# Reordering the start-up phase: weight loads, gather waits, first-block maxima and second-layer weight preparation

A Trainium2 kernel in raw Bass, reviewed for correctness before it was run.

## The reference

~~~python
import numpy as np
import jax
import jax.numpy as jnp
def _softmax(x, axis=-1):
    return jax.nn.softmax(x, axis=axis)
def _gelu(x):
    return jax.nn.gelu(x, approximate=True)
def _silu(x):
    return jax.nn.silu(x)
def _sigmoid(x):
    return jax.nn.sigmoid(x)
def _layernorm(x, axis=-1, eps=1e-05):
    m = jnp.mean(x, axis=axis, keepdims=True)
    v = jnp.var(x, axis=axis, keepdims=True)
    return (x - m) / jnp.sqrt(v + eps)
def _scatter_add(tgt, idx, src, axis=0):
    return tgt.at[idx].add(src)
def _segment_sum(src, seg, n):
    return jax.ops.segment_sum(src, seg, n)
kernel_name = 'mk_adaln_ffn_d1_seqx_r4_644fcb'
def setup_inputs(seed: int=0):
    np.random.seed(seed)
    _w = jnp.asarray
    def _rec_inputs():
        import jax
        import jax.numpy as jnp
        _rk = jax.random.key(seed)
        x = -7.109e-05 + 0.9999 * jax.random.normal(jax.random.fold_in(_rk, 1), (128, 64, 512), jnp.float32)
        _lenS = 64 - jax.random.randint(jax.random.fold_in(_rk, 7), (128,), 0, max(1, 64 // 4) + 1, jnp.int32)
        _lenS2 = 64 - jax.random.randint(jax.random.fold_in(_rk, 8), (128,), 0, max(1, 64 // 4) + 1, jnp.int32)
        itok_B_1_198 = jax.random.randint(jax.random.fold_in(_rk, 11), (128,), 1, 199, jnp.int32)
        return (x, itok_B_1_198)
    x, itok_B_1_198 = _rec_inputs()
    def _L0_cond_setup():
        import jax, jax.numpy as jnp
        import numpy as np
        B, C, T = (128, 64, 512)
        S, D = (200, 64)
        key = jax.random.key(seed)
        k1, k2, k3 = jax.random.split(key, 3)
        x = jax.random.normal(k1, (B, C, T), dtype=jnp.float32)
        conditions = jax.random.randint(k2, (B,), 0, S, dtype=jnp.int64)
        weights = jax.random.normal(k3, (S, C, D), dtype=jnp.float32) / jnp.sqrt(jnp.float32(C))
        return {'x': x, 'conditions': conditions, 'weights': weights}
    _L0_cond_all = _L0_cond_setup()
    _L0_cond_in = {k: v for k, v in _L0_cond_all.items() if k in ('weights',)}
    del _L0_cond_all
    def _L0_ffn_setup():
        import jax, jax.numpy as jnp
        import numpy as np
        THRESHOLD = 0.05
        ACT_BITS = 4
        QMAX = 2 ** (ACT_BITS - 1) - 1
        EPS = 1e-08
        def ternarize(W, threshold):
            absW = jnp.abs(W)
            delta = threshold * jnp.max(absW)
            mask = absW > delta
            n = jnp.maximum(jnp.sum(mask), 1)
            alpha = jnp.sum(jnp.where(mask, absW, 0.0)) / n
            Wt = alpha * jnp.sign(W) * mask
            return W + jax.lax.stop_gradient(Wt - W)
        def ternary_linear(x, W, b, threshold=THRESHOLD):
            Wq = ternarize(W, threshold)
            return jnp.einsum('bsd,hd->bsh', x, Wq) + b
        def fp4_activation(x):
            scale = jnp.max(jnp.abs(x)) / QMAX + EPS
            q = jnp.clip(jnp.round(x / scale), -QMAX, QMAX) * scale
            return x + jax.lax.stop_gradient(q - x)
        key = jax.random.key(seed)
        k1, k2, k3, k4, k5 = jax.random.split(key, 5)
        B, S, D, H = (2, 1024, 512, 2048)
        x = jax.random.normal(k1, (B, S, D), dtype=jnp.float32)
        W1 = jax.random.normal(k2, (H, D), dtype=jnp.float32) * (1.0 / np.sqrt(D))
        b1 = jax.random.normal(k3, (H,), dtype=jnp.float32) * 0.02
        W2 = jax.random.normal(k4, (D, H), dtype=jnp.float32) * (1.0 / np.sqrt(H))
        b2 = jax.random.normal(k5, (D,), dtype=jnp.float32) * 0.02
        return {'x': x, 'W1': W1, 'b1': b1, 'W2': W2, 'b2': b2}
    _L0_ffn_all = _L0_ffn_setup()
    _L0_ffn_in = {k: v for k, v in _L0_ffn_all.items() if k in ('W1', 'b1', 'W2', 'b2')}
    del _L0_ffn_all
    return {'x': x, 'itok_B_1_198': itok_B_1_198, 'L0_cond_weights': _L0_cond_in['weights'], 'L0_ffn_W1': _L0_ffn_in['W1'], 'L0_ffn_b1': _L0_ffn_in['b1'], 'L0_ffn_W2': _L0_ffn_in['W2'], 'L0_ffn_b2': _L0_ffn_in['b2']}
def reference(x, itok_B_1_198, L0_cond_weights, L0_ffn_W1, L0_ffn_b1, L0_ffn_W2, L0_ffn_b2):
    import jax
    import jax.numpy as jnp
    def _L0_cond_ref(x, conditions, weights):
        import jax, jax.numpy as jnp
        import numpy as np
        B, C, T = (128, 64, 512)
        S, D = (200, 64)
        w = weights[conditions]
        return jnp.einsum('bct,bcd->bdt', x, w)
    def _L0_ffn_ref(x, W1, b1, W2, b2):
        import jax, jax.numpy as jnp
        import numpy as np
        THRESHOLD = 0.05
        ACT_BITS = 4
        QMAX = 2 ** (ACT_BITS - 1) - 1
        EPS = 1e-08
        def ternarize(W, threshold):
            absW = jnp.abs(W)
            delta = threshold * jnp.max(absW)
            mask = absW > delta
            n = jnp.maximum(jnp.sum(mask), 1)
            alpha = jnp.sum(jnp.where(mask, absW, 0.0)) / n
            Wt = alpha * jnp.sign(W) * mask
            return W + jax.lax.stop_gradient(Wt - W)
        def ternary_linear(x, W, b, threshold=THRESHOLD):
            Wq = ternarize(W, threshold)
            return jnp.einsum('bsd,hd->bsh', x, Wq) + b
        def fp4_activation(x):
            scale = jnp.max(jnp.abs(x)) / QMAX + EPS
            q = jnp.clip(jnp.round(x / scale), -QMAX, QMAX) * scale
            return x + jax.lax.stop_gradient(q - x)
        h = ternary_linear(x, W1, b1)
        h = jax.nn.gelu(h, approximate=False)
        y = ternary_linear(h, W2, b2)
        return fp4_activation(y)
    x = x + _L0_ffn_ref(_L0_cond_ref(x, itok_B_1_198, L0_cond_weights), L0_ffn_W1, L0_ffn_b1, L0_ffn_W2, L0_ffn_b2)
    return x
_drawn_inputs = setup_inputs
def setup_inputs(seed=0):
    import zlib
    import numpy as np
    out = dict(_drawn_inputs(seed))
    spreads = {}
    factors = {}
    for name, (base, spread) in spreads.items():
        noise = np.random.default_rng([zlib.crc32(name.encode()), seed]).standard_normal(out[name].shape)
        drawn = base * np.exp(spread * noise) if base else spread * noise
        out[name] = jnp.asarray(drawn.astype(out[name].dtype))
    for name, factor in factors.items():
        out[name] = (out[name] * factor).astype(out[name].dtype)
    return out
~~~

## The kernel before

This version passed the check below.

~~~python
import concourse.bass as bass
from concourse import mybir
from concourse.alu_op_type import AluOpType as ALU
from contextlib import ExitStack
FP32 = mybir.dt.float32
FP16 = mybir.dt.float16
I32 = mybir.dt.int32
ACT = mybir.ActivationFunctionType
AX = mybir.AxisListType
RMAX = bass.bass_isa.ReduceOp.max
RADD = bass.bass_isa.ReduceOp.add
P = 128
def build(nc, x, cond, wcond, W1, b1, W2, b2, out):
    B, C, T = x.shape
    S = wcond.shape[0]
    H = W1.shape[0]
    ROWS = B * C
    R = 512
    NB = ROWS // R
    RT = R // P
    KT = T // P
    HT = H // P
    WCH = 4
    HC = HT // WCH
    THRESHOLD, QMAX, EPS = 0.05, 7.0, 1e-8
    TOP = float(2 ** 14)
    TINY = float(2.0 ** -100)
    EXPONENT = 0x7F800000
    MAGIC = 1.5 * 2 ** 23
    HB = 4
    BB = R // C
    HALF = BB // 2
    DIRECT = 2
    x_v = x.rearrange("b c t -> (b c) t").rearrange("(n p) t -> p n t", p=P)
    x_cbt = x.rearrange("b c t -> c b t")
    out_v = out.rearrange("b c t -> (b c) t").rearrange("(n p) t -> p n t", p=P)
    w_rows = wcond.rearrange("s c d -> (s c) d")
    W1_v = W1.rearrange("(j p) t -> p j t", p=P)
    W2_v = W2.rearrange("(n p) h -> p n h", p=P)
    ctx = ExitStack()
    with ctx:
        def sb(name, shape, dt):
            return ctx.enter_context(nc.sbuf_tensor(name, shape, dt))
        def pb(name, shape, dt):
            return ctx.enter_context(nc.psum_tensor(name, shape, dt))
        def sem(name):
            return ctx.enter_context(nc.semaphore(name))
        NY = NB - 2
        y = sb("y", [P, NY, RT, T], FP32)
        yx = sb("yx", [P, RT, T], FP32)
        yc = sb("yc", [P, RT, T], FP32)
        wts = sb("wts", [P, 2 * KT * H + 2 * HT * R], FP16)
        T1T = wts[:, 0:KT * H].rearrange("p (k h) -> p k h", k=KT)
        T2T = wts[:, KT * H:2 * KT * H].rearrange("p (j n) -> p j n", j=HT)
        hsp = wts[:, 2 * KT * H:].rearrange("p (a j r) -> p a j r", a=2, j=HT)
        g = sb("g", [P, HB, R], FP32)
        xs = sb("xs", [P, BB, T], FP16)
        b2b = sb("b2b", [P, T], FP32)
        wg = sb("wg", [P, BB, C], FP32)
        ws = sb("ws", [P, 2, BB, C], FP16)
        condb = sb("condb", [P, B], I32)
        idx = sb("idx", [P, B], I32)
        ids = sb("ids", [P, BB], I32)
        ident = sb("ident", [P, P], FP16)
        nident = sb("nident", [P, P], FP16)
        idf = sb("idf", [HT, HT], FP32)
        ones = sb("ones", [P, P], FP16)
        b1r = sb("b1r", [HT, P], FP32)
        b1t = sb("b1t", [P, HT], FP32)
        st = sb("st", [P, 96], FP32)
        ymax = sb("ymax", [P, NB * RT], FP32)
        def y_of(b):
            return y[:, b, :, :] if b < NY else (yx, yc)[b - NY][:, :, :]
        xd = yx[:, :, :]
        csp = yc[:, :, :].bitcast(FP16).rearrange("p r t -> p (r t)")\
            .rearrange("p (a k r) -> p a k r", a=2, k=KT)
        def f16(ap):
            return ap.bitcast(FP16).rearrange("p s r t -> p (s r t)")
        w1abs = y[:, 0:4, :, :].rearrange("p s r t -> p (s r) t")
        w1s = y[:, 4:8, :, :].rearrange("p s r t -> p (s r) t")
        w2s = y[:, 8:12, :, :].rearrange("p s r t -> p (s r t)").rearrange("p (n h) -> p n h", n=RT)
        pos1 = f16(y[:, 12:14, :, :]).rearrange("p (j t) -> p j t", j=HT)
        neg1 = hsp[:, 0, :, :]
        pos2 = f16(y[:, 0:2, :, :]).rearrange("p (n h) -> p n h", n=RT)
        neg2 = f16(y[:, 2:4, :, :]).rearrange("p (n h) -> p n h", n=RT)
        dump_v = y[:, 12, :, :].rearrange("p r t -> p (r t)")
        dump_a = y[:, 13, :, :].rearrange("p r t -> p (r t)")
        xdirect = [hsp[:, 1, :, :].rearrange("p j r -> p (j r)").bitcast(FP32)[0:C, :],
                   y[0:C, 4:6, :, :].rearrange("p s r t -> p (s r t)")]
        xdirect = [a.rearrange("p (b t) -> p b t", b=BB) for a in xdirect]
        cf = g[:, :, :]
        flat = [T1T.rearrange("p k h -> p (k h)")[:, 0:2 * RT * T].bitcast(FP32),
                T1T.rearrange("p k h -> p (k h)")[:, 2 * RT * T:4 * RT * T].bitcast(FP32),
                g[:, :, :].rearrange("p j r -> p (j r)"),
                xs[:, :, :].rearrange("p b t -> p (b t)").bitcast(FP32)]
        EARLY = len(flat)
        rest = wts[:, KT * H:].bitcast(FP32)
        flat += [rest[:, i * RT * T:(i + 1) * RT * T] for i in range(6)]
        xtail = [a.rearrange("p (r t) -> p r t", r=RT) for a in flat]
        XS = len(xtail)
        idt = xs[:, 0, 0:2 * B].bitcast(I32)
        slots = iter(range(96))
        def stat(n=1):
            s = [next(slots) for _ in range(n)]
            return st[:, s[0]:s[0] + n]
        wm1, wm2 = stat(WCH), stat(WCH)
        mx1, mx1r = stat(2), stat(2)
        mx2, mx2r = stat(), stat()
        dl1, nd1, dl2, nd2 = stat(), stat(), stat(), stat()
        rs1, rs1s, rs1r = stat(WCH), stat(), stat()
        n1, n1c, sm1, alpha1, alpha1p = stat(), stat(), stat(), stat(), stat()
        sp2, sn2 = stat(RT), stat(RT)
        sp2s, sn2s, ss2, ss2r = stat(), stat(), stat(), stat()
        sm2 = stat()
        xw, xwr, bxw, pxw, rxw, sxw = (stat(2) for _ in range(6))
        cinv = stat(2)
        n2, n2c, alpha2 = stat(), stat(), stat()
        pm, ms, mr = stat(KT), stat(2), stat(2)
        bc, pc, rc, s_c = stat(), stat(), stat(), stat()
        bh, bh2, ph, rh, s_h = stat(), stat(), stat(), stat(), stat()
        ascale, yscale = stat(), stat()
        ym, ymr, qs, qi = stat(), stat(), stat(), stat()
        magp, magn, zero, first_gelu = stat(), stat(), stat(), stat()
        psH = pb("psH", [P, HB, R], FP32)
        psC = pb("psC", [P, KT, HALF * C], FP32)
        psY = pb("psY", [P, 2, T], FP32)
        psN = psC[:, :, :].rearrange("p k r -> p (k r)").rearrange("p (i n) -> p i n", i=2)
        cond_loaded, b1_loaded, b2_loaded = sem("cond_loaded"), sem("b1_loaded"), sem("b2_loaded")
        w1_loaded = [sem(f"w1_loaded{c}") for c in range(WCH)]
        w2_loaded = [sem(f"w2_loaded{c}") for c in range(RT)]
        w_gathered = sem("w_gathered")
        pool_waited = sem("pool_waited")
        pool_step, consts_made, ids_made = sem("pool_step"), sem("consts_made"), sem("ids_made")
        b1_turned, zero_made = sem("b1_turned"), sem("zero_made")
        b1_ready = sem("b1_ready")
        w1abs_made = sem("w1abs_made")
        relu_summed = sem("relu_summed")
        max1_part, max1_all = sem("max1_part"), sem("max1_all")
        max2_part, max2_all = sem("max2_part"), sem("max2_all")
        sum1_part, sum1_all = sem("sum1_part"), sem("sum1_all")
        sum2_part, sum2_all = sem("sum2_part"), sem("sum2_all")
        delta1_ready = sem("delta1_ready")
        t1_made, t2_made = sem("t1_made"), sem("t2_made")
        w_turned, w_stored = sem("w_turned"), sem("w_stored")
        n1_counted, n2_counted = sem("n1_counted"), sem("n2_counted")
        n_read = sem("n_read")
        xd_loaded, xdirect_loaded = sem("xd_loaded"), sem("xdirect_loaded")
        xw_part, xw_all, xscale_ready = sem("xw_part"), sem("xw_all"), sem("xscale_ready")
        xhi_made, x_split = sem("xhi_made"), sem("x_split")
        w2_summed = sem("w2_summed")
        c_made, c_copied = sem("c_made"), sem("c_copied")
        cmax_part, cmax_all = sem("cmax_part"), sem("cmax_all")
        cscale_ready, hscale_ready = sem("cscale_ready"), sem("hscale_ready")
        chi_made, c_split = sem("chi_made"), sem("c_split")
        h_summed, g_made, hhi_made, h_split = sem("h_summed"), sem("g_made"), sem("hhi_made"), sem("h_split")
        y_summed, y_stored, y_maxed = sem("y_summed"), sem("y_stored"), sem("y_maxed")
        dve_step = sem("dve_step")
        ymax_part, ymax_all, q_ready = sem("ymax_part"), sem("ymax_all"), sem("q_ready")
        xt_loaded = [sem(f"xt_loaded{s}") for s in range(XS)]
        q_rounded, q_clipped, q_whole, o_made = sem("q_rounded"), sem("q_clipped"), sem("q_whole"), sem("o_made")
        o_stored = sem("o_stored")
        block = ctx.enter_context(nc.Block())
        @block.sync
        def _(sp):
            def load_direct(b):
                sp.dma_start(xdirect[b], x_cbt[:, b * BB:(b + 1) * BB, :]).then_inc(xdirect_loaded, 16)
            def load_half(n, first_batch):
                for a in range(2):
                    sp.dma_start(xd[a * C:(a + 1) * C, :, :], x_cbt[:, bass.ds(first_batch, HALF), :])\
                        .then_inc(xd_loaded, 16)
            sp.dma_start(condb[:, :], cond.rearrange("(a b) -> a b", a=1).to_broadcast([P, B])).then_inc(cond_loaded, 16)
            for c in range(WCH):
                sp.dma_start(w1s[:, c * HC:(c + 1) * HC, :], W1_v[:, c * HC:(c + 1) * HC, :]).then_inc(w1_loaded[c], 16)
                if c == 0:
                    load_direct(0)
            for n in range(RT):
                sp.dma_start(w2s[:, n, :], W2_v[:, n, :]).then_inc(w2_loaded[n], 16)
            load_half(0, DIRECT * BB)
            sp.wait_ge(t1_made, WCH)
            sp.wait_ge(w1abs_made, WCH)
            load_direct(1)
            with sp.Fori(1, 2 * (NB - DIRECT)) as n:
                sp.wait_ge(x_split, n)
                load_half(n, n * HALF + DIRECT * BB)
            def load_tail(b):
                sp.dma_start(xtail[b % XS], x_v[:, b * RT:(b + 1) * RT, :]).then_inc(xt_loaded[b % XS], 16)
            sp.wait_ge(h_summed, NB * HT)
            sp.wait_ge(c_made, 2 * NB)
            for b in range(2):
                load_tail(b)
            sp.wait_ge(h_split, NB * HT)
            for b in range(2, EARLY):
                load_tail(b)
            sp.wait_ge(y_summed, NB * RT)
            for b in range(EARLY, XS):
                load_tail(b)
            for b in range(NB):
                sp.wait_ge(o_made, b + 1)
                sp.dma_start(out_v[:, b * RT:(b + 1) * RT, :], y_of(b)).then_inc(o_stored, 16)
                if b + XS < NB:
                    load_tail(b + XS)
            sp.wait_ge(o_stored, 16 * NB)
        @block.gpsimd
        def _(pool):
            steps = [0]
            def link(ins):
                steps[0] += 1
                ins.then_inc(pool_step, 1)
                pool.wait_ge(pool_step, steps[0])
            nc.gpsimd.iota(idx[0:C, :], [[0, B]], base=0, channel_multiplier=1)
            link(nc.gpsimd.iota(idx[C:P, :], [[0, B]], base=0, channel_multiplier=1))
            pool.wait_ge(cond_loaded, 16)
            link(nc.gpsimd.tensor_scalar(idt, condb[:, :], 0.0, float(S), ALU.is_lt, ALU.mult))
            link(nc.gpsimd.tensor_tensor(idt, idt, condb[:, :], ALU.add))
            link(nc.gpsimd.tensor_scalar(idt, idt, 0.0, float(S - 1), ALU.max, ALU.min))
            link(nc.gpsimd.tensor_scalar(idt, idt, float(C), None, ALU.mult))
            link(nc.gpsimd.tensor_tensor(idx[:, :], idx[:, :], idt, ALU.add))
            def gather(b, columns):
                nc.gpsimd.tensor_copy(ids[:, :], columns).then_inc(ids_made, 1)
                pool.wait_ge(ids_made, b + 1)
                pool.sem_inc(pool_waited, 1)
                for j in range(BB):
                    nc.gpsimd.indirect_dma_start(
                        out=wg[:, j, :], out_offset=None, in_=w_rows[:, :],
                        in_offset=bass.IndirectOffsetOnAxis(ap=ids[:, j:j + 1], axis=0)).then_inc(w_gathered, 16)
            gather(0, idx[:, 0:BB])
            nc.gpsimd.memset(ident[:, :], 0.0)
            nc.gpsimd.memset(nident[:, :], 0.0)
            nc.gpsimd.memset(idf[:, :], 0.0)
            link(nc.gpsimd.memset(ones[:, :], 1.0))
            for m, n, v in ((ident, P, 1.0), (nident, P, -1.0), (idf, HT, 1.0)):
                link(nc.gpsimd.affine_select(out=m[:, :], in_=m[:, :], compare_op=ALU.not_equal, fill=v,
                                             base=0, pattern=[[-1, n]], channel_multiplier=1))
            pool.sem_inc(consts_made, 1)
            def all_max(part, count, out_ap, in_ap, all_sem):
                pool.wait_ge(part, count)
                pool.sem_inc(pool_waited, 1)
                nc.gpsimd.partition_all_reduce(out_ap, in_ap, P, RMAX).then_inc(all_sem, 1)
            def all_max_c(b):
                all_max(cmax_part, b + 1, mr, ms, cmax_all)
            all_max(max1_part, 1, mx1r, mx1, max1_all)
            pool.wait_ge(c_made, 2)
            gather(1, idx[:, BB:2 * BB])
            all_max_c(0)
            pool.wait_ge(sum1_part, 1)
            nc.gpsimd.partition_all_reduce(rs1r, rs1s, P, RADD).then_inc(sum1_all, 1)
            all_max(max2_part, 1, mx2r, mx2, max2_all)
            pool.wait_ge(sum2_part, 1)
            nc.gpsimd.partition_all_reduce(ss2r, ss2, P, RADD).then_inc(sum2_all, 1)
            def block_step(i, columns):
                all_max_c(i + 1)
                gather(i + 2, columns)
                for h in range(2):
                    all_max(xw_part, 2 * i + 1 + h, xwr, xw, xw_all)
            block_step(0, idx[:, 2 * BB:3 * BB])
            with pool.Fori(1, NB - 2) as i:
                pool.wait_ge(x_split, 2 * i)
                block_step(i, idx[:, bass.ds((i + 2) * BB, BB)])
            all_max_c(NB - 1)
            pool.wait_ge(ymax_part, 1)
            nc.gpsimd.partition_all_reduce(ymr, ym, P, RMAX).then_inc(ymax_all, 1)
        @block.tensor
        def _(pe):
            def condition(b, half, direct=False):
                if direct:
                    pe.wait_ge(xdirect_loaded, 16 * b + 16)
                    pe.wait_ge(w_gathered, 16 * BB * (b + 1))
                else:
                    pe.wait_ge(x_split, 2 * (b - DIRECT) + half + 1)
                if not (isinstance(b, int) and b == 0 and half == 0):
                    pe.wait_ge(c_copied, 2 * b + half)
                for k in range(KT):
                    tk = slice(k * P, (k + 1) * P)
                    for j in range(HALF):
                        n = half * HALF + j
                        o = psC[:, k, j * C:(j + 1) * C]
                        if direct:
                            last = nc.tensor.matmul(o, xdirect[b][:, n, tk], wg[0:C, n, :], start=True, stop=True)
                        else:
                            for a in range(2):
                                last = nc.tensor.matmul(o, xs[:, n, tk], ws[:, a, n, :], start=(a == 0), stop=(a == 1))
                last.then_inc(c_made, 1)
            def first(b, j, wait_bank=True):
                if wait_bank:
                    pe.wait_ge(g_made, HT * b + j - HB + 1)
                for k in range(KT):
                    for a in range(2):
                        last = nc.tensor.matmul(psH[:, j % HB, :], T1T[:, k, j * P:(j + 1) * P], csp[:, a, k, :],
                                                start=(k == 0 and a == 0), stop=(k == KT - 1 and a == 1))
                last.then_inc(h_summed, 1)
            def second(b, r, wait_bank=True):
                if wait_bank:
                    pe.wait_ge(y_stored, RT * b + r - 1)
                for j in range(HT):
                    if r == 0:
                        pe.wait_ge(h_split, HT * b + j + 1)
                    for a in range(2):
                        last = nc.tensor.matmul(psY[:, r % 2, :], hsp[:, a, j, r * P:(r + 1) * P], T2T[:, j, :],
                                                start=(j == 0 and a == 0), stop=(j == HT - 1 and a == 1))
                last.then_inc(y_summed, 1)
            def count(bank, masks, ended, sem_ended, begun):
                for m in range(len(masks)):
                    last = nc.tensor.matmul(psN[:, bank, :], ones[:, :], masks[m], start=(begun and m == 0),
                                            stop=(ended and m == len(masks) - 1))
                if ended:
                    last.then_inc(sem_ended, 1)
            def turn(n, pieces):
                if n >= 2:
                    pe.wait_ge(w_stored, n - 1)
                for q, (pos, neg) in enumerate(pieces):
                    o = psY[:, n % 2, q * P:(q + 1) * P]
                    nc.tensor.matmul(o, pos, ident[:, :], start=True, stop=False)
                    last = nc.tensor.matmul(o, neg, nident[:, :], start=False, stop=True)
                last.then_inc(w_turned, 1)
            def turn1(j):
                pe.wait_ge(t1_made, j // HC + 1)
                tk = [slice(k * P, (k + 1) * P) for k in range(KT)]
                turn(j, [(pos1[:, j, t], neg1[:, j, t]) for t in tk])
            def turn2(j):
                pe.wait_ge(t2_made, j // HC + 1)
                h = slice(j * P, (j + 1) * P)
                turn(HT + j, [(pos2[:, n, h], neg2[:, n, h]) for n in range(RT)])
            def count1(c):
                pe.wait_ge(t1_made, c + 1)
                count(0, [m[:, j, :] for m in (pos1, neg1) for j in range(c * HC, (c + 1) * HC)],
                      c == WCH - 1, n1_counted, c == 0)
            def count2(c):
                pe.wait_ge(t2_made, c + 1)
                hc = slice(c * HC * P, (c + 1) * HC * P)
                count(1, [m[:, n, hc] for m in (pos2, neg2) for n in range(RT)], c == WCH - 1, n2_counted, c == 0)
            pe.wait_ge(consts_made, 1)
            pe.wait_ge(b1_loaded, 16)
            nc.tensor.transpose(psH[:, 0, 0:HT], b1r[:, :], idf[:, :]).then_inc(b1_turned, 1)
            condition(0, 0, direct=True)
            condition(0, 1, direct=True)
            pe.wait_ge(c_copied, 2)
            pe.wait_ge(b1_ready, 1)
            for c in range(WCH):
                count1(c)
                for j in (2 * c, 2 * c + 1):
                    turn1(j)
            pe.wait_ge(c_split, 1)
            for j in range(HT):
                if HT // 2 <= j + HB < HT:
                    turn1(j + HB)
                pe.wait_ge(w_stored, j + 1)
                first(0, j, wait_bank=j >= HB)
                if j >= HT - HB:
                    turn2(j - (HT - HB))
            for c in range(WCH):
                count2(c)
                for j in range(HB + 3 * c, HB + 3 * c + 3):
                    turn2(j)
            pe.wait_ge(w_stored, 2 * HT)
            pe.wait_ge(n_read, 2)
            def block_step(i, first_block):
                condition(i + 1, 0, direct=first_block)
                second(i, 0, wait_bank=not first_block)
                condition(i + 1, 1, direct=first_block)
                second(i, 1, wait_bank=not first_block)
                for r in range(2, RT):
                    second(i, r)
                pe.wait_ge(c_split, i + 2)
                for j in range(HT):
                    first(i + 1, j)
            block_step(0, True)
            with pe.Fori(1, NB - 1) as i:
                block_step(i, False)
            for r in range(RT):
                second(NB - 1, r)
        @block.scalar
        def _(act):
            act.dma_start(b1r[:, :], b1.rearrange("(j p) -> j p", p=P)).then_inc(b1_loaded, 16)
            act.dma_start(b2b[:, :], b2.rearrange("(a n) -> a n", a=1).to_broadcast([P, T])).then_inc(b2_loaded, 16)
            def copy_c(b, half, direct=False):
                act.wait_ge(c_made, 2 * b + half + 1)
                rows = slice(half * HALF * C, (half + 1) * HALF * C)
                nc.scalar.activation(cf[:, :, rows], psC[:, :, :], ACT.Copy,
                                     scale=1.0 if direct else cinv[:, half:half + 1]).then_inc(c_copied, 1)
            def high_x(n, half):
                act.wait_ge(xscale_ready, n + 1)
                js = slice(half * HALF, (half + 1) * HALF)
                nc.scalar.activation(xs[:, js, :], xd, ACT.Copy, scale=sxw[:, 0:1])
                nc.scalar.activation(ws[:, 0, js, :], wg[:, js, :], ACT.Copy, scale=sxw[:, 1:2]).then_inc(xhi_made, 1)
            def high_c(b):
                act.wait_ge(cscale_ready, b + 1)
                act.wait_ge(c_copied, 2 * b + 2)
                nc.scalar.activation(csp[:, 0, :, :], cf, ACT.Copy, scale=s_c).then_inc(chi_made, 1)
            def gelu(b, j, wait_slot=True):
                act.wait_ge(h_summed, HT * b + j + 1)
                if wait_slot:
                    act.wait_ge(h_split, HT * b + j - HB + 1)
                nc.scalar.activation(g[:, j % HB, :], psH[:, j % HB, :], ACT.Gelu, bias=b1t[:, j:j + 1],
                                     scale=ascale).then_inc(g_made, 1)
            def high_h(b, j):
                act.wait_ge(g_made, HT * b + j + 1)
                nc.scalar.activation(hsp[:, 0, j, :], g[:, j % HB, :], ACT.Copy, scale=s_h).then_inc(hhi_made, 1)
            def hidden(b, beside):
                act.wait_ge(hscale_ready, b + 1)
                act.wait_ge(c_split, b + 1)
                for j in range(HT):
                    gelu(b, j, wait_slot=j >= HB)
                    if j:
                        high_h(b, j - 1)
                    beside(j)
                high_h(b, HT - 1)
            def store1(j):
                act.wait_ge(w_turned, j + 1)
                nc.scalar.activation(T1T[:, :, j * P:(j + 1) * P],
                                     psY[:, j % 2, :].rearrange("p (k h) -> p k h", k=KT), ACT.Copy).then_inc(w_stored, 1)
            def store2(j):
                act.wait_ge(w_turned, HT + j + 1)
                nc.scalar.activation(T2T[:, j, :], psY[:, j % 2, :], ACT.Copy).then_inc(w_stored, 1)
            act.wait_ge(zero_made, 1)
            nc.scalar.activation(first_gelu, zero, ACT.Gelu)
            for c in range(WCH):
                act.wait_ge(w1_loaded[c], 16)
                nc.scalar.activation(w1abs[:, c * HC:(c + 1) * HC, :], w1s[:, c * HC:(c + 1) * HC, :], ACT.Abs)\
                    .then_inc(w1abs_made, 1)
            copy_c(0, 0, direct=True)
            copy_c(0, 1, direct=True)
            act.wait_ge(delta1_ready, 1)
            act.wait_ge(w1abs_made, WCH)
            for c in range(WCH):
                part = w1abs[:, c * HC:(c + 1) * HC, :]
                nc.scalar.activation(part, part, ACT.Relu, bias=nd1, accum_out=rs1[:, c:c + 1]).then_inc(relu_summed, 1)
                if c == 1:
                    high_c(0)
                for j in (2 * c, 2 * c + 1):
                    store1(j)
            hidden(0, lambda j: store1(j + HB) if HT // 2 <= j + HB < HT else
                   store2(j - (HT - HB)) if j >= HT - HB else None)
            for j in range(HB, HT):
                store2(j)
            for n in range(RT):
                nc.scalar.activation(dump_a, w2s[:, n, :], ACT.Relu, bias=nd2, accum_out=sp2[:, n:n + 1])\
                    .then_inc(w2_summed, 1)
                act.wait_ge(w2_summed, n + 1)
            def block_step(i, direct=False, last=False):
                act.wait_ge(h_split, HT * i + HT)
                copy_c(i + 1, 0, direct)
                copy_c(i + 1, 1, direct)
                high_c(i + 1)
                if not last:
                    high_x(2 * i, 0)
                hidden(i + 1, lambda j: high_x(2 * i + 1, 1) if j == 5 and not last else None)
            block_step(0, direct=True)
            with act.Fori(1, NB - 2) as i:
                block_step(i)
            block_step(NB - 2, last=True)
            act.wait_ge(q_ready, 1)
            def rounded(b, block_y):
                nc.scalar.activation(block_y, block_y, ACT.Identity, scale=qi, bias=magp).then_inc(q_rounded, 1)
            def whole(b, block_y):
                act.wait_ge(q_clipped, b + 1)
                nc.scalar.activation(block_y, block_y, ACT.Identity, bias=magn).then_inc(q_whole, 1)
            rounded(0, y_of(0))
            for b in range(1, NB):
                rounded(b, y_of(b))
                whole(b - 1, y_of(b - 1))
            whole(NB - 1, y_of(NB - 1))
        @block.vector
        def _(dve):
            steps = [0]
            def link(ins):
                steps[0] += 1
                ins.then_inc(dve_step, 1)
                dve.wait_ge(dve_step, steps[0])
            def bits(ap):
                return ap.bitcast(I32)
            def max_c(b, lk):
                dve.wait_ge(c_copied, 2 * b + 2)
                lk(nc.vector.tensor_reduce(pm, cf, AX.X, ALU.max, apply_absolute_value=True))
                nc.vector.tensor_reduce(ms[:, 0:1], pm, AX.X, ALU.max)
                nc.vector.tensor_reduce(ms[:, 1:2], pm, AX.X, ALU.add).then_inc(cmax_part, 1)
            def scale_c(b, lk):
                dve.wait_ge(cmax_all, b + 1)
                lk(nc.vector.tensor_scalar(bc, mr[:, 0:1], TINY, None, ALU.max))
                lk(nc.vector.tensor_scalar(bits(pc), bits(bc), EXPONENT, None, ALU.bitwise_and))
                lk(nc.vector.reciprocal(rc, pc))
                nc.vector.tensor_scalar(s_c, rc, TOP, None, ALU.mult).then_inc(cscale_ready, 1)
            def scale_h(b, lk):
                lk(nc.vector.tensor_scalar(bh, mr[:, 1:2], alpha1p, mx1r[:, 1:2], ALU.mult, ALU.add))
                lk(nc.vector.tensor_scalar(bh2, bh, TINY, None, ALU.max))
                lk(nc.vector.tensor_scalar(bits(ph), bits(bh2), EXPONENT, None, ALU.bitwise_and))
                lk(nc.vector.reciprocal(rh, ph))
                nc.vector.tensor_scalar(s_h, rh, TOP, None, ALU.mult)
                nc.vector.tensor_scalar(ascale, pc, 1.0 / TOP, alpha1, ALU.mult, ALU.mult).then_inc(hscale_ready, 1)
            def low_c(b):
                dve.wait_ge(chi_made, b + 1)
                dve.wait_ge(cscale_ready, b + 1)
                nc.vector.scalar_tensor_tensor(out=csp[:, 1, :, :].rearrange("p k r -> p (k r)"),
                                               in0=cf.rearrange("p k r -> p (k r)"), scalar=s_c,
                                               in1=csp[:, 0, :, :].rearrange("p k r -> p (k r)"),
                                               op0=ALU.mult, op1=ALU.subtract).then_inc(c_split, 1)
            def low_h(b, j):
                dve.wait_ge(hhi_made, HT * b + j + 1)
                nc.vector.scalar_tensor_tensor(out=hsp[:, 1, j, :], in0=g[:, j % HB, :], scalar=s_h,
                                               in1=hsp[:, 0, j, :], op0=ALU.mult, op1=ALU.subtract).then_inc(h_split, 1)
            def store_y(b, r, tile_y):
                dve.wait_ge(y_summed, RT * b + r + 1)
                nc.vector.scalar_tensor_tensor(out=tile_y, in0=psY[:, r % 2, :], scalar=yscale, in1=b2b[:, :],
                                               op0=ALU.mult, op1=ALU.add).then_inc(y_stored, 1)
            def max_y(b, r, tile_y, slot, wait_last=True):
                dve.wait_ge(y_stored, RT * b + r + 1)
                if wait_last:
                    dve.wait_ge(y_maxed, RT * b + r)
                nc.vector.tensor_reduce(slot, tile_y, AX.X, ALU.max, apply_absolute_value=True).then_inc(y_maxed, 1)
            def masks(pos, neg, w, dl, nd):
                nc.vector.tensor_scalar(pos, w, dl, None, ALU.is_gt)
                return nc.vector.tensor_scalar(neg, w, nd, None, ALU.is_lt)
            def max_xw(n, half, b):
                dve.wait_ge(xd_loaded, 32 * n + 32)
                dve.wait_ge(w_gathered, 16 * BB * b + 16 * BB)
                js = slice(half * HALF, (half + 1) * HALF)
                nc.vector.tensor_reduce(xw[:, 0:1], xd, AX.XY, ALU.max, apply_absolute_value=True)
                nc.vector.tensor_reduce(xw[:, 1:2], wg[:, js, :], AX.XY, ALU.max, apply_absolute_value=True)\
                    .then_inc(xw_part, 1)
            def scale_xw(n, half, lk):
                dve.wait_ge(xw_all, n + 1)
                lk(nc.vector.tensor_scalar(bxw, xwr, TINY, None, ALU.max))
                lk(nc.vector.tensor_scalar(bits(pxw), bits(bxw), EXPONENT, None, ALU.bitwise_and))
                lk(nc.vector.reciprocal(rxw, pxw))
                nc.vector.tensor_scalar(sxw, rxw, TOP, None, ALU.mult).then_inc(xscale_ready, 1)
                lk(nc.vector.tensor_scalar(cinv[:, half:half + 1], pxw[:, 0:1], 1.0 / TOP, None, ALU.mult))
                lk(nc.vector.tensor_scalar(cinv[:, half:half + 1], cinv[:, half:half + 1], 1.0 / TOP, pxw[:, 1:2],
                                           ALU.mult, ALU.mult))
            def low_x(n, half):
                dve.wait_ge(xhi_made, n + 1)
                dve.wait_ge(xscale_ready, n + 1)
                js = slice(half * HALF, (half + 1) * HALF)
                def flat(ap):
                    return ap.rearrange("p b t -> p (b t)")
                low = flat(xs[C:P, js, :])
                nc.vector.scalar_tensor_tensor(out=low, in0=flat(xd[C:P, :, :]), scalar=sxw[C:P, 0:1], in1=low,
                                               op0=ALU.mult, op1=ALU.subtract)
                nc.vector.scalar_tensor_tensor(out=flat(ws[:, 1, js, :]), in0=flat(wg[:, js, :]), scalar=sxw[:, 1:2],
                                               in1=flat(ws[:, 0, js, :]), op0=ALU.mult, op1=ALU.subtract)\
                    .then_inc(x_split, 1)
            nc.vector.memset(magp, MAGIC)
            nc.vector.memset(zero, 0.0).then_inc(zero_made, 1)
            nc.vector.memset(magn, -MAGIC)
            dve.wait_ge(b1_turned, 1)
            nc.vector.tensor_copy(b1t[:, :], psH[:, 0, 0:HT]).then_inc(b1_ready, 1)
            dve.wait_ge(b1_ready, 1)
            nc.vector.tensor_reduce(mx1[:, 1:2], b1t[:, :], AX.X, ALU.max, apply_absolute_value=True)
            for c in range(WCH):
                dve.wait_ge(w1_loaded[c], 16)
                last = nc.vector.tensor_reduce(wm1[:, c:c + 1], w1s[:, c * HC:(c + 1) * HC, :], AX.XY, ALU.max,
                                               apply_absolute_value=True)
            link(last)
            nc.vector.tensor_reduce(mx1[:, 0:1], wm1, AX.X, ALU.max).then_inc(max1_part, 1)
            dve.wait_ge(max1_all, 1)
            nc.vector.tensor_scalar(dl1, mx1r[:, 0:1], THRESHOLD, None, ALU.mult)
            link(nc.vector.tensor_scalar(nd1, mx1r[:, 0:1], -THRESHOLD, None, ALU.mult))
            dve.sem_inc(delta1_ready, 1)
            for c in range(WCH):
                j = slice(c * HC, (c + 1) * HC)
                flat = "p j t -> p (j t)"
                masks(pos1[:, j, :].rearrange(flat), neg1[:, j, :].rearrange(flat), w1s[:, j, :].rearrange(flat),
                      dl1, nd1).then_inc(t1_made, 1)
                if c == 0:
                    max_c(0, link)
                if c == 1:
                    scale_c(0, link)
            dve.wait_ge(n1_counted, 1)
            nc.vector.tensor_reduce(n1, psN[:, 0, :], AX.X, ALU.add).then_inc(n_read, 1)
            low_c(0)
            dve.wait_ge(relu_summed, WCH)
            nc.vector.tensor_reduce(rs1s, rs1, AX.X, ALU.add).then_inc(sum1_part, 1)
            dve.wait_ge(n_read, 1)
            link(nc.vector.tensor_scalar(n1c, n1, 1.0, None, ALU.max))
            link(nc.vector.reciprocal(n1c, n1c))
            dve.wait_ge(sum1_all, 1)
            link(nc.vector.scalar_tensor_tensor(out=sm1, in0=n1, scalar=dl1, in1=rs1r, op0=ALU.mult, op1=ALU.add))
            link(nc.vector.tensor_scalar(alpha1, sm1, n1c, None, ALU.mult))
            link(nc.vector.tensor_scalar(alpha1p, alpha1, float(P), None, ALU.mult))
            scale_h(0, link)
            for n in range(RT):
                dve.wait_ge(w2_loaded[n], 16)
                last = nc.vector.tensor_reduce(wm2[:, n:n + 1], w2s[:, n, :], AX.X, ALU.max,
                                               apply_absolute_value=True)
                if n < RT - 1:
                    low_h(0, n)
            link(last)
            nc.vector.tensor_reduce(mx2, wm2, AX.X, ALU.max).then_inc(max2_part, 1)
            low_h(0, RT - 1)
            dve.wait_ge(max2_all, 1)
            nc.vector.tensor_scalar(dl2, mx2r, THRESHOLD, None, ALU.mult)
            link(nc.vector.tensor_scalar(nd2, mx2r, -THRESHOLD, None, ALU.mult))
            for j in range(RT, HT):
                low_h(0, j)
                if j % 3 == 2:
                    c = j // 3 - 1
                    hc = slice(c * HC * P, (c + 1) * HC * P)
                    masks(pos2[:, :, hc], neg2[:, :, hc], w2s[:, :, hc], dl2, nd2).then_inc(t2_made, 1)
            dve.wait_ge(w_turned, HT)
            for n in range(RT):
                link(nc.vector.scalar_tensor_tensor(out=dump_v, in0=w2s[:, n, :], scalar=dl2,
                                                    in1=zero.to_broadcast([P, H]), op0=ALU.add, op1=ALU.min,
                                                    accum_out=sn2[:, n:n + 1]))
            nc.vector.tensor_reduce(sn2s, sn2, AX.X, ALU.add)
            dve.wait_ge(n2_counted, 1)
            nc.vector.tensor_reduce(n2, psN[:, 1, :], AX.X, ALU.add).then_inc(n_read, 1)
            dve.wait_ge(w2_summed, RT)
            link(nc.vector.tensor_reduce(sp2s, sp2, AX.X, ALU.add))
            nc.vector.tensor_tensor(ss2, sp2s, sn2s, ALU.subtract).then_inc(sum2_part, 1)
            dve.wait_ge(n_read, 2)
            link(nc.vector.tensor_scalar(n2c, n2, 1.0, None, ALU.max))
            link(nc.vector.reciprocal(n2c, n2c))
            dve.wait_ge(sum2_all, 1)
            link(nc.vector.scalar_tensor_tensor(out=sm2, in0=n2, scalar=dl2, in1=ss2r, op0=ALU.mult, op1=ALU.add))
            link(nc.vector.tensor_scalar(alpha2, sm2, n2c, None, ALU.mult))
            link(nc.vector.tensor_scalar(yscale, ph, 1.0 / TOP, alpha2, ALU.mult, ALU.mult))
            dve.wait_ge(b2_loaded, 16)
            def block_step(i, tile_y, slot, lk, first_block, last_block=False):
                store_y(i, 0, tile_y(0))
                max_y(i, 0, tile_y(0), slot(0), wait_last=not first_block)
                max_c(i + 1, lk)
                scale_c(i + 1, lk)
                scale_h(i + 1, lk)
                store_y(i, 1, tile_y(1))
                low_c(i + 1)
                max_y(i, 1, tile_y(1), slot(1))
                if not last_block:
                    max_xw(2 * i, 0, i + 2)
                store_y(i, 2, tile_y(2))
                max_y(i, 2, tile_y(2), slot(2))
                if not last_block:
                    scale_xw(2 * i, 0, lk)
                    low_x(2 * i, 0)
                store_y(i, 3, tile_y(3))
                max_y(i, 3, tile_y(3), slot(3))
                lk(nc.vector.tensor_scalar(yscale, ph, 1.0 / TOP, alpha2, ALU.mult, ALU.mult))
                for j in range(HT):
                    low_h(i + 1, j)
                    if last_block:
                        continue
                    if j == 1:
                        max_xw(2 * i + 1, 1, i + 2)
                    if j == 3:
                        scale_xw(2 * i + 1, 1, lk)
                    if j == 6:
                        low_x(2 * i + 1, 1)
            def tiles_of(b):
                return lambda r: y_of(b)[:, r, :], lambda r: ymax[:, RT * b + r:RT * b + r + 1]
            block_step(0, *tiles_of(0), link, True)
            STEPS = 19
            start = steps[0] - STEPS
            with dve.Fori(1, NY) as i:
                done = [0]
                def lk(ins):
                    done[0] += 1
                    ins.then_inc(dve_step, 1)
                    dve.wait_ge(dve_step, STEPS * i + (start + done[0]))
                block_step(i, lambda r: y[:, bass.ds(i, 1), r, :].rearrange("p s t -> p (s t)"),
                           lambda r: ymax[:, bass.ds(RT * i + r, 1)], lk, False)
                assert done[0] == STEPS, done
            steps[0] += STEPS * (NY - 1)
            block_step(NB - 2, *tiles_of(NB - 2), link, False, last_block=True)
            tile_y, slot = tiles_of(NB - 1)
            for r in range(RT):
                store_y(NB - 1, r, tile_y(r))
                max_y(NB - 1, r, tile_y(r), slot(r))
            dve.wait_ge(y_maxed, RT * NB)
            nc.vector.tensor_reduce(ym, ymax[:, :], AX.X, ALU.max).then_inc(ymax_part, 1)
            dve.wait_ge(ymax_all, 1)
            link(nc.vector.tensor_scalar(qs, ymr, 1.0 / QMAX, EPS, ALU.mult, ALU.add))
            nc.vector.reciprocal(qi, qs).then_inc(q_ready, 1)
            def clipped(b, block_y):
                dve.wait_ge(q_rounded, b + 1)
                nc.vector.tensor_scalar(block_y, block_y, MAGIC + QMAX, MAGIC - QMAX, ALU.min, ALU.max)\
                    .then_inc(q_clipped, 1)
            def added(b, block_y):
                dve.wait_ge(q_whole, b + 1)
                dve.wait_ge(xt_loaded[b % XS], 16 * (b // XS + 1))
                nc.vector.scalar_tensor_tensor(out=block_y.rearrange("p r t -> p (r t)"),
                                               in0=block_y.rearrange("p r t -> p (r t)"), scalar=qs,
                                               in1=xtail[b % XS].rearrange("p r t -> p (r t)"),
                                               op0=ALU.mult, op1=ALU.add).then_inc(o_made, 1)
            for b in range(NB + 1):
                if b < NB:
                    clipped(b, y_of(b))
                if b:
                    added(b - 1, y_of(b - 1))
_INS = ['x', 'itok_B_1_198', 'L0_cond_weights', 'L0_ffn_W1', 'L0_ffn_b1', 'L0_ffn_W2', 'L0_ffn_b2']
def kernel(**inputs):
    import numpy as _np
    import concourse.bacc as _bacc
    from concourse import mybir as _mybir
    from concourse.bass_utils import run_bass_kernel_spmd as _run
    nc = _bacc.Bacc("TRN2", target_bir_lowering=False, num_devices=1,
                    dynamic_dma_scratch_size=4096)
    arrays, args = {}, []
    for name in _INS:
        a = _np.ascontiguousarray(inputs[name])
        arrays[f"in_{name}"] = a
        args.append(nc.dram_tensor(f"in_{name}", a.shape, _mybir.dt.from_np(a.dtype), kind="ExternalInput").ap())
    out = nc.dram_tensor("out_0", arrays["in_x"].shape, FP32, kind="ExternalOutput").ap()
    build(nc, *args, out)
    r = _run(nc, [arrays], core_ids=[0])
    return r.results[0]["out_0"]
~~~

## The change

The change shortens the prologue before the steady block loop. The W2 loads are held back until the first gather of conditioned weights has landed. The first conditioning matmuls start on half a gather instead of a whole one. On the vector engine the bias maximum, the first block's maximum and scale, and the W2 maxima move to places where the engine would otherwise wait.

~~~diff
--- before.py
+++ after.py
@@ -172,8 +172,9 @@
             for c in range(WCH):
                 sp.dma_start(w1s[:, c * HC:(c + 1) * HC, :], W1_v[:, c * HC:(c + 1) * HC, :]).then_inc(w1_loaded[c], 16)
                 if c == 0:
                     load_direct(0)
+            sp.wait_ge(w_gathered, 16 * BB)
             for n in range(RT):
                 sp.dma_start(w2s[:, n, :], W2_v[:, n, :]).then_inc(w2_loaded[n], 16)
             load_half(0, DIRECT * BB)
             sp.wait_ge(t1_made, WCH)
@@ -263,9 +264,9 @@
         def _(pe):
             def condition(b, half, direct=False):
                 if direct:
                     pe.wait_ge(xdirect_loaded, 16 * b + 16)
-                    pe.wait_ge(w_gathered, 16 * BB * (b + 1))
+                    pe.wait_ge(w_gathered, 16 * BB * b + 16 * HALF * (half + 1))
                 else:
                     pe.wait_ge(x_split, 2 * (b - DIRECT) + half + 1)
                 if not (isinstance(b, int) and b == 0 and half == 0):
                     pe.wait_ge(c_copied, 2 * b + half)
@@ -539,17 +540,17 @@
                     .then_inc(x_split, 1)
             nc.vector.memset(magp, MAGIC)
             nc.vector.memset(zero, 0.0).then_inc(zero_made, 1)
             nc.vector.memset(magn, -MAGIC)
-            dve.wait_ge(b1_turned, 1)
-            nc.vector.tensor_copy(b1t[:, :], psH[:, 0, 0:HT]).then_inc(b1_ready, 1)
-            dve.wait_ge(b1_ready, 1)
-            nc.vector.tensor_reduce(mx1[:, 1:2], b1t[:, :], AX.X, ALU.max, apply_absolute_value=True)
             for c in range(WCH):
                 dve.wait_ge(w1_loaded[c], 16)
                 last = nc.vector.tensor_reduce(wm1[:, c:c + 1], w1s[:, c * HC:(c + 1) * HC, :], AX.XY, ALU.max,
                                                apply_absolute_value=True)
             link(last)
+            dve.wait_ge(b1_turned, 1)
+            nc.vector.tensor_copy(b1t[:, :], psH[:, 0, 0:HT]).then_inc(b1_ready, 1)
+            dve.wait_ge(b1_ready, 1)
+            nc.vector.tensor_reduce(mx1[:, 1:2], b1t[:, :], AX.X, ALU.max, apply_absolute_value=True)
             nc.vector.tensor_reduce(mx1[:, 0:1], wm1, AX.X, ALU.max).then_inc(max1_part, 1)
             dve.wait_ge(max1_all, 1)
             nc.vector.tensor_scalar(dl1, mx1r[:, 0:1], THRESHOLD, None, ALU.mult)
             link(nc.vector.tensor_scalar(nd1, mx1r[:, 0:1], -THRESHOLD, None, ALU.mult))
@@ -558,15 +559,20 @@
                 j = slice(c * HC, (c + 1) * HC)
                 flat = "p j t -> p (j t)"
                 masks(pos1[:, j, :].rearrange(flat), neg1[:, j, :].rearrange(flat), w1s[:, j, :].rearrange(flat),
                       dl1, nd1).then_inc(t1_made, 1)
-                if c == 0:
+                if c == 2:
                     max_c(0, link)
-                if c == 1:
-                    scale_c(0, link)
+            scale_c(0, link)
+            def max_w2(n):
+                dve.wait_ge(w2_loaded[n], 16)
+                return nc.vector.tensor_reduce(wm2[:, n:n + 1], w2s[:, n, :], AX.X, ALU.max,
+                                               apply_absolute_value=True)
+            max_w2(0)
             dve.wait_ge(n1_counted, 1)
             nc.vector.tensor_reduce(n1, psN[:, 0, :], AX.X, ALU.add).then_inc(n_read, 1)
             low_c(0)
+            max_w2(1)
             dve.wait_ge(relu_summed, WCH)
             nc.vector.tensor_reduce(rs1s, rs1, AX.X, ALU.add).then_inc(sum1_part, 1)
             dve.wait_ge(n_read, 1)
             link(nc.vector.tensor_scalar(n1c, n1, 1.0, None, ALU.max))
@@ -575,23 +581,20 @@
             link(nc.vector.scalar_tensor_tensor(out=sm1, in0=n1, scalar=dl1, in1=rs1r, op0=ALU.mult, op1=ALU.add))
             link(nc.vector.tensor_scalar(alpha1, sm1, n1c, None, ALU.mult))
             link(nc.vector.tensor_scalar(alpha1p, alpha1, float(P), None, ALU.mult))
             scale_h(0, link)
-            for n in range(RT):
-                dve.wait_ge(w2_loaded[n], 16)
-                last = nc.vector.tensor_reduce(wm2[:, n:n + 1], w2s[:, n, :], AX.X, ALU.max,
-                                               apply_absolute_value=True)
-                if n < RT - 1:
-                    low_h(0, n)
-            link(last)
+            max_w2(2)
+            low_h(0, 0)
+            link(max_w2(3))
             nc.vector.tensor_reduce(mx2, wm2, AX.X, ALU.max).then_inc(max2_part, 1)
-            low_h(0, RT - 1)
+            for j in range(1, 4):
+                low_h(0, j)
             dve.wait_ge(max2_all, 1)
             nc.vector.tensor_scalar(dl2, mx2r, THRESHOLD, None, ALU.mult)
             link(nc.vector.tensor_scalar(nd2, mx2r, -THRESHOLD, None, ALU.mult))
-            for j in range(RT, HT):
+            for j in range(4, HT):
                 low_h(0, j)
-                if j % 3 == 2:
+                if j % 3 == 1:
                     c = j // 3 - 1
                     hc = slice(c * HC * P, (c + 1) * HC * P)
                     masks(pos2[:, :, hc], neg2[:, :, hc], w2s[:, :, hc], dl2, nd2).then_inc(t2_made, 1)
             dve.wait_ge(w_turned, HT)
~~~

## The check

The check is the build for the chip, then a run in the instruction-level simulator with its race detector on. The run must end, and the outputs must be finite and agree with the reference within bounds. The ways it can end:

A. it passes
B. a data race: two accesses to the same memory (SBUF, PSUM or DRAM) that nothing orders, a PSUM bank conflict among them
C. a semaphore race: a wait that different increments can meet, or an increment or clear that is not ordered with a wait and can change what the wait sees
D. deadlock or hang: instructions wait on each other for ever, whether the build finds the cycle, the simulator stops, or the run times out
E. NaN or inf turns up in an output or on the way
F. wrong values: finite, but they differ from the reference by more than the check allows
G. a read of memory that was never written or still holds another tile's data, or an access out of bounds
H. the build refuses the kernel: no space, an operand or instruction that the hardware rules do not allow, or a check of the builder such as low-precision accumulation
I. the chip stops the program with an error

## The review, before the run

Sizes: C=64, R=512, BB=8, HALF=4, HT=16, WCH=RT=4, NB=16.

**Least trusted: the half-gather wait.** `condition(..., direct=True)` now waits for `16 * BB * b + 16 * HALF * (half + 1)`. For b=0 that is 64, then 128. For b=1 it is 192, then 256.

`gather` issues eight `indirect_dma_start` calls back to back, each with `.then_inc(w_gathered, 16)` on the one semaphore. No wait separates them, so all eight can be in flight at once.

A count of 64 does not name DMAs 0 to 3. Each DMA contributes 16 separate engine increments, so 64 can be made partly from DMAs 4 to 7. The Trainium skill's DMA page says that DMAs sharing a semaphore in flight can fill each other's count, and that the same queue does not order completion. The matmul on `wg[0:C, n, :]`, n=0..3, can therefore start before its rows land.

The old wait, `16 * BB * (b + 1)`, asked for the full total, which only all eight can meet. The rest of the kernel keeps that discipline:
- `w1_loaded[c]` and `w2_loaded[n]` are one semaphore per transfer, `xt_loaded[s]` one per slot.
- `xd_loaded` is waited on only at `32 * n + 32`, the sum of both DMAs.
- `o_stored` is waited on only at its final total.

Nothing in the passing version shows that an intermediate count of concurrent DMAs is tolerated. The opposing possibility is that the detector treats the Pool queue as FIFO, in which case the wait is accepted.

**Other waits on `w_gathered`.** SP's new wait for 128 is a full total. gather(1) starts after `pool.wait_ge(c_made, 2)`, which follows PE's wait for 128, so it cannot contribute early. gather(0) depends only on `condb` and Pool work, so SP cannot deadlock there.

**Bias move.** DVE now does the four W1 maxima before `b1_turned`. PE's transpose needs only `consts_made` and `b1_loaded`. PE writes psH again only after `b1_ready`. Both columns of `mx1` are written before or by the instruction that raises `max1_part`. Safe.

**First-block scale.** `max_c(0)` sits after mask chunk 2 and `scale_c(0)` after chunk 3. The masks wait for nothing from PE that itself needs a mask. ACT's `high_c(0)` stalls store1(2) and PE's turn1(4) until `cscale_ready`, but DVE reaches that without either. Pool serves max1, gather(1), then `all_max_c(0)`, matching DVE's order. No cycle.

**SP's `load_direct(1)`.** `t1_made >= 4` still follows `max_c(0)`, because chunk 3 comes after it. It therefore implies `c_copied >= 2`, and the first `xdirect_loaded` transfer was already consumed. The `w1s` readers are finished too.

**W2 maxima.** Each n is reduced once. `link(max_w2(3))` orders all four columns before `mx2`. `w2s` has its own loads.

**low_h order.** The calls are j=0, then 1..3, then 4..15, which is 16 in total. gelu(4) needs `h_split` 1, supplied by j=0. low_h(0,3) needs high_h(0,3), issued after gelu(4). PE's first(0,4) needs `g_made` 1 and turn1(8) needs `w_stored` 7, both met. No hang.

**W2 masks.** `j % 3 == 1` gives j=4,7,10,13, so c=0,1,2,3 and four `t2_made` increments. `pos2`/`neg2` overlay `w1abs`, whose last ACT use is covered by `relu_summed >= 4`.

**Reuse of `hsp`.** high_h(0,j) overwrites `neg1` row j only after store1(j) and the n1 count. `psN` bank 0 is still read after `n1_counted`.

**Step counts and numerics.** The `link` calls are moved, not added or dropped, and `start` is computed from `steps[0]`, so `STEPS = 19` holds. The arithmetic, shapes and operand placement are unchanged.

Chances: A 0.24, B 0.10, C 0.60, D 0.02, E 0.01, F 0.01, G 0.01, H 0.01, I 0.00.

Forecast: C.

## The result

The version failed with a semaphore race.

~~~text
SemaphoreRace: PE (I-349) waits for semaphore $111 w_gathered >= 64, which can be met by Pool (I-160) (incremented it to 16), Pool (I-163) (incremented it to 32), Pool (I-166) (incremented it to 48), Pool (I-169) (incremented it to 64) and also by Pool (I-172) (incremented it to 80), Pool (I-175) (incremented it to 96), Pool (I-178) (incremented it to 112), Pool (I-181) (incremented it to 128): on hardware the wait may pass after either.
~~~

## The repair

A later version passed the same check. Against the failing version:

~~~diff
--- before.py
+++ after.py
@@ -128,7 +128,7 @@
         cond_loaded, b1_loaded, b2_loaded = sem("cond_loaded"), sem("b1_loaded"), sem("b2_loaded")
         w1_loaded = [sem(f"w1_loaded{c}") for c in range(WCH)]
         w2_loaded = [sem(f"w2_loaded{c}") for c in range(RT)]
-        w_gathered = sem("w_gathered")
+        w_gathered = [sem("w_gathered0"), sem("w_gathered1")]
         pool_waited = sem("pool_waited")
         pool_step, consts_made, ids_made = sem("pool_step"), sem("consts_made"), sem("ids_made")
         b1_turned, zero_made = sem("b1_turned"), sem("zero_made")
@@ -173,7 +173,7 @@
                 sp.dma_start(w1s[:, c * HC:(c + 1) * HC, :], W1_v[:, c * HC:(c + 1) * HC, :]).then_inc(w1_loaded[c], 16)
                 if c == 0:
                     load_direct(0)
-            sp.wait_ge(w_gathered, 16 * BB)
+            sp.wait_ge(w_gathered[1], 16 * HALF)
             for n in range(RT):
                 sp.dma_start(w2s[:, n, :], W2_v[:, n, :]).then_inc(w2_loaded[n], 16)
             load_half(0, DIRECT * BB)
@@ -223,7 +223,7 @@
                 for j in range(BB):
                     nc.gpsimd.indirect_dma_start(
                         out=wg[:, j, :], out_offset=None, in_=w_rows[:, :],
-                        in_offset=bass.IndirectOffsetOnAxis(ap=ids[:, j:j + 1], axis=0)).then_inc(w_gathered, 16)
+                        in_offset=bass.IndirectOffsetOnAxis(ap=ids[:, j:j + 1], axis=0)).then_inc(w_gathered[j // HALF], 16)
             gather(0, idx[:, 0:BB])
             nc.gpsimd.memset(ident[:, :], 0.0)
             nc.gpsimd.memset(nident[:, :], 0.0)
@@ -265,7 +265,7 @@
             def condition(b, half, direct=False):
                 if direct:
                     pe.wait_ge(xdirect_loaded, 16 * b + 16)
-                    pe.wait_ge(w_gathered, 16 * BB * b + 16 * HALF * (half + 1))
+                    pe.wait_ge(w_gathered[half], 16 * HALF * (b + 1))
                 else:
                     pe.wait_ge(x_split, 2 * (b - DIRECT) + half + 1)
                 if not (isinstance(b, int) and b == 0 and half == 0):
@@ -512,7 +512,7 @@
                 return nc.vector.tensor_scalar(neg, w, nd, None, ALU.is_lt)
             def max_xw(n, half, b):
                 dve.wait_ge(xd_loaded, 32 * n + 32)
-                dve.wait_ge(w_gathered, 16 * BB * b + 16 * BB)
+                dve.wait_ge(w_gathered[half], 16 * HALF * b + 16 * HALF)
                 js = slice(half * HALF, (half + 1) * HALF)
                 nc.vector.tensor_reduce(xw[:, 0:1], xd, AX.XY, ALU.max, apply_absolute_value=True)
                 nc.vector.tensor_reduce(xw[:, 1:2], wg[:, js, :], AX.XY, ALU.max, apply_absolute_value=True)\
~~~

## Why

**The fault.** `gather` issues eight `indirect_dma_start` calls in a loop over `BB`. Each ends in `.then_inc(w_gathered, 16)`, and no wait stands between them. All eight can therefore be in flight on one semaphore.

The old consumer waited for `16 * BB * (b + 1)`, which is 128 for b=0. Only all eight DMAs together make 128. The change asks for `16 * BB * b + 16 * HALF * (half + 1)`. With BB=8 and HALF=4 that is 64 for b=0, half=0.

64 is four DMAs' worth of increments out of eight that are open, and the count does not say which four. The wait is meant to guard `wg[0:C, n, :]` for n=0..3, so it needs the DMAs of j=0..3 in particular.

**The message.** It names the wait as `w_gathered >= 64` on PE. Among the direct waits, only `condition(0, 0, direct=True)` asks for 64. It lists eight Pool increments, reaching 16, 32, 48 and so on to 128. These are the eight trips of `gather(0, ...)`: `gather(1, ...)` follows `pool.wait_ge(c_made, 2)`, so it cannot start before both halves of block 0 have been consumed. The first four increments are the intended ones. The last four are those the message introduces with "and also by".

The wait for b=1, half=0 asks for 192 while the count can run from 128 to 256, so it has the same shape. The message does not mention it. Whether it would have been reported next was not run.

**What removes it.** The semaphore becomes a pair, `w_gathered = [sem("w_gathered0"), sem("w_gathered1")]`. The increment becomes `.then_inc(w_gathered[j // HALF], 16)`, and the PE wait becomes `pe.wait_ge(w_gathered[half], 16 * HALF * (b + 1))`. Each half now has its own four DMAs, and 64 is the full total of those four.

The next gather cannot top the count up early. gather(1) waits for `c_made` 2. gather(2) follows `all_max_c(1)`, which needs block 1's `c_copied` and so both of block 1's condition calls. This cures the fault: the value now identifies exactly the transfers the matmuls read, and the early start on half a gather is kept.

**Lines that only follow from the split.** `max_xw` now waits for `w_gathered[half]` at `16 * HALF * b + 16 * HALF`. That is enough because the part of `wg` it reads is `wg[:, js, :]`, which that half's DMAs write. Its former wait asked for a full gather's total and was not the fault.

SP's hold before the W2 loads becomes `sp.wait_ge(w_gathered[1], 16 * HALF)`. It does not wait on the first half's semaphore, but neither the W2 loads nor the `load_half` after them reads or writes `wg`, so for `wg` the hold is just a delay.

**Lines that have nothing to do with it.** The moved bias copy, the moved `max_c(0, link)` and `scale_c(0, link)`, `max_w2`, the new `low_h` order and the shifted W2 mask chunks all stand unchanged in the version that passed.

**Not settled.** The runs do not show whether the failing version would have given right values in the simulator had the checker been off.

## On a chip

It could do harm on a chip too: PE could multiply rows of `wg` that have not landed yet, and no error would be raised by the wait. This rests on the page "DMA: Bandwidth & Descriptors" of the Trainium skill, which says that up to 16 engines finish a DMA independently and each adds one, and that stale data was seen on trn2 when in-flight DMAs shared a semaphore. For example, thirteen engines done with five DMAs each already make 65 while three have finished nothing; this kernel was not run on a chip.

## The review in hindsight

The review named the failing wait, the failing value and the right letter. The deciding step was to set the number against what was in flight: "A count of 64 does not name DMAs 0 to 3." It first established that eight DMAs share the semaphore with nothing between them, and afterwards noted that the old value was a full total, "which only all eight can meet."

It then compared the new wait with the kernel's other DMA semaphores, where every wait is on a semaphore of its own or on the total of what has been issued on it by then. That showed that the earlier pass was no evidence for intermediate counts.

It also separated the two new waits on `w_gathered`. It cleared SP's wait because 128 is a full total and gather(1) cannot contribute early. The message does not name that wait, and the repair keeps the hold in adapted form, on the second half's semaphore; the wait for 128 as reviewed was not run by itself. The vector-engine moves it cleared are unchanged in the passing version.

It left 0.24 on a pass in case the detector treats the Pool queue as FIFO. The message closes that possibility for this checker.

## What to carry to other kernels

When a change lowers a wait so that work can start on part of a batch of DMAs, list every DMA that may add to that semaphore before the wait passes. Treat the wait as unsound unless its value is the total the semaphore reaches once all of them have completed, or every DMA it leaves out is issued only after the counted ones have been waited for; otherwise an intermediate value does not say which transfers have landed, even when one queue issued them all in order. To start on a part, give that part its own semaphore, and check that the next round cannot begin incrementing it before this round's total has been waited for.
